# A change to a kernel

A Trainium2 kernel in raw Bass. Each change is traced through the code before it is run; then its result is given, and at the end why.

## The inputs

From the reference program:

~~~python
kernel_name = 'mk_xattn_ffn_d1_seqx_r4_99e47b'
~~~

The reference program's inputs, by name, type and shape:

~~~text
x: float32 [8, 512, 256]
ctx_512: float32 [8, 1024, 128]
L0_xattn_Wk: float32 [256, 256]
L0_xattn_bk: float32 [256]
L0_xattn_Wq: float32 [256, 256]
L0_xattn_bq: float32 [256]
L0_xattn_Wv: float32 [256, 256]
L0_xattn_bv: float32 [256]
L0_xattn_Wck: float32 [128, 256]
L0_xattn_bck: float32 [256]
L0_xattn_Wcq: float32 [256, 256]
L0_xattn_bcq: float32 [256]
L0_xattn_Wcv: float32 [128, 256]
L0_xattn_bcv: float32 [256]
L0_xattn_Wp: float32 [256, 256]
L0_xattn_bp: float32 [256]
L0_ffn_gate_w: float32 [8, 256]
L0_ffn_ln_gamma: float32 [256]
L0_ffn_ln_beta: float32 [256]
L0_ffn_fc1s: float32 [8, 1024, 256]
L0_ffn_b1s: float32 [8, 1024]
L0_ffn_fc2s: float32 [8, 256, 1024]
L0_ffn_b2s: float32 [8, 256]
~~~

## The kernel

This version passes the check below. Parts that the changes do not touch are left out, as marked.

~~~python
import itertools
from collections import namedtuple
from contextlib import ExitStack
import concourse.bass as bass
from concourse import mybir
F32 = mybir.dt.float32
F32R = mybir.dt.float32r
BF16 = mybir.dt.bfloat16
I32 = mybir.dt.int32
U32 = mybir.dt.uint32
ALU = mybir.AluOpType
ACT = mybir.ActivationFunctionType
AX = mybir.AxisListType
P = 128
H, D = 16, 16
UH = 4
# ... lines 17 to 21 left out
SIDES = 2
SIDE = P // SIDES
MAX_ROWS = SIDE - SHIFT_ROWS
# ... lines 25 to 27 left out
LOWEST = -3e38
# ... lines 29 to 35 left out
SCORE_BANKS = 3
RING = 4
BANKS = SCORE_BANKS + RING
# ... lines 39 to 41 left out
PROJ_PIECES = ("proj0", "proj1")
# ... lines 43 to 45 left out
Q_COLS, K_COLS = 1024, 1536
# ... lines 47 to 78 left out
ALONE = PROLOGUE.index(("v", 0))
UNWEIGHTED = 2
WARM_UP = 6
PIECE_EVERY = 5
def piece_beside(a):
    n = ALONE + a // PIECE_EVERY
# ... lines 85 to 90 stand in the diff
def copies(names):
    return sum(is_copied(name) for name in names)
def prologue_piece(n):
    name, half = PROLOGUE[n]
    return Piece(name, half, 0, 0, n, copies([name for name, _ in PROLOGUE[:n + 1]]))
def earlier(b, first, count):
    n = count([name for name, _ in PROLOGUE])
    if not first:
        n = n + count([p[2] for p in pieces(True, False)]) + (b - 1) * count([p[2] for p in pieces(False, False)])
# ... lines 100 to 161 left out
    return turns[k], False
MAX_ORDER = [(kind, SIDES * pair + side, t, chunk)
             for pair in range(UH // SIDES) for t in range(4)
# ... lines 165 to 171 stand in the diff
    NT = T // P
    NC_T = TC // P
    E = w["fc1s"].shape[0]
    assert T == 512 and C == 2 * P and CC == P and NC_T == CROSS_IT and NT == SELF_ITS + 1
    with ExitStack() as stack:
        def sb(name, shape, dt=F32):
            return stack.enter_context(nc.sbuf_tensor(name, shape, dt))
        def ps(name, shape):
            return stack.enter_context(nc.psum_tensor(name, shape, F32))
        def sem(name):
            return stack.enter_context(nc.semaphore(name))
# ... lines 183 to 186 left out
        x_sb = sb("x_sb", [P, NT, C])
# ... lines 188 to 191 left out
        w_q = sb("w_q", [P, KT, C]); w_k = sb("w_k", [P, KT, C]); w_v = sb("w_v", [P, KT, C])
        w_cq = sb("w_cq", [P, KT, C]); w_p = sb("w_p", [P, KT, C])
        w_ck = sb("w_ck", [P, C]); w_cv = sb("w_cv", [P, C])
        bias = sb("bias", [P, 4, 2])
        bias_v = sb("bias_v", [P, 3, KT])
        bias_p = sb("bias_p", [P, C])
        gateT = sb("gateT", [P, KT, E])
        u_sb = sb("u_sb", [P, 2, T])
        y_sb = sb("y_sb", [P, NT, C])
# ... lines 201 to 208 stand in the diff
        mean_var = sb("mean_var", [P, 2, NT, 2])
        rstd = sb("rstd", [P, 2, NT])
        minus_half = sb("minus_half", [P, NT])
        ident = sb("ident", [P, P])
        causal = sb("causal", [P, T])
        masked = sb("masked", [P, 2, T], BF16)
        ones_row = sb("ones_row", [P, T])
# ... lines 216 to 220 left out
        bank_ps = ps("bank_ps", [P, BANKS, T])
        out_ps = ps("out_ps", [P, T])
        weights_in = sem("weights_in"); rest_in = sem("rest_in")
        consts = sem("consts")
        x_in = sem("x_in"); c_in = sem("c_in"); xr_in = sem("xr_in")
        stats_done = [sem("stats0_done"), sem("stats1_done")]
        mv_done = [sem("mv0_done"), sem("mv1_done")]
        rstd_step = [sem("rstd0_step"), sem("rstd1_step")]
        ln_done = [sem("ln0_done"), sem("ln1_done")]
        piece_full = sem("piece_full")
        copied = sem("copied"); proj_added = sem("proj_added")
# ... lines 232 to 248 left out
        y_part = sem("y_part"); y_done = sem("y_done")
        pool_set = sem("pool_set"); q_clear = sem("q_clear"); k_clear = sem("k_clear"); ones_set = sem("ones_set"); ones_in = sem("ones_in")
        xb_done = sem("xb_done")
# ... lines 252 to 258 stand in the diff
            return 2 * len(HALF_PIECES) * piece.of + len(HALF_PIECES) * piece.half + HALF_PIECES.index(piece.name)
        def freed(piece):
            if piece.name == "shift":
# ... lines 262 to 299 left out
        def _(sp):
            def load_tokens(n):
                sp.dma_start(x_sb[:], tokens(x, n)).then_inc(x_in, 16)
            def load_context(n):
                sp.dma_start(ctxT[:], ctx_in[n]).then_inc(c_in, 16)
# ... lines 305 to 330 left out
            def fill(slot, halves, scores=None):
                if scores is not None:
                    sp.wait_ge(scores_ready, scores)
                hf, at = slot // 2, slot % 2 * UH * D
# ... lines 335 to 337 left out
                for r in range(len(Q_PART)):
                    for side in range(SIDES):
                        rows = slice(SIDE * side + D * r, SIDE * side + D * r + D)
# ... lines 341 to 344 left out
            def fill_directly(slot, pair, of_q, landed):
                a, e = (0, Q_COLS) if of_q else (Q_COLS, Q_COLS + K_COLS)
                stack = q_stack if of_q else k_stack
                for r, part in enumerate(Q_PART if of_q else K_PART):
                    for side in range(SIDES):
                        at = D * (UH * slot + SIDES * pair + side)
# ... lines 351 to 353 left out
            def put_shift(slot, number):
# ... lines 355 to 358 left out
                rows = shift_dram[slot % 2].rearrange("t (h s n) -> s t h n", s=SIDES, n=Q_COLS)
# ... lines 360 to 362 left out
            def store_results(n, done):
                sp.wait_ge(expert_scores, done)
                sp.dma_start(tokens(z_rows, n), z_sb[:]).then_inc(z_out, 16)
                sp.wait_ge(base_done, done)
                sp.dma_start(tokens(out, n), x1[:]).then_inc(base_out, 16)
            def stored(batches):
                sp.wait_ge(z_out, 16 * batches)
                sp.wait_ge(base_out, 16 * batches)
            def load_residual(n):
                sp.dma_start(x1[:], tokens(x, n)).then_inc(xr_in, 16)
# ... lines 373 to 409 left out
            sp.wait_ge(*freed(prologue_piece(PROLOGUE.index(("qc", 0)))))
            fill_directly(0, 0, True, first_in[0])
            sp.wait_ge(*freed(prologue_piece(PROLOGUE.index(("kc1", 0)))))
# ... lines 413 to 421 left out
            for side in range(SIDES):
                rows = k_stack[SIDE * side + MAX_ROWS:SIDE * side + SIDE].rearrange("p s h n -> p (s h n)").bitcast(F32)
                sp.dma_start(rows.rearrange("p (c n) -> p c n", n=T),
                             ones_row[0:SHIFT_ROWS].unsqueeze(1).broadcast_to(
                                 [SHIFT_ROWS, UNITS * UH // SIDES * K_COLS // T, T])).then_inc(ones_in, 16)
            put_shift(0, 0)
            sp.wait_ge(*freed(prologue_piece(PROLOGUE.index(("y0T1", 0)))))
# ... lines 429 to 431 left out
            batch(0, True, False, True)
            for b in range(1, MORE):
                batch(b, False, False, True)
# ... lines 435 to 441 stand in the diff
        def self_span(t, at):
            return Span(t, t * P, 0, t * P, at, at + T - t * P)
        def score_spans(i):
# ... lines 445 to 448 left out
            return [self_span(SELF_ITS - 1, 0), self_span(SELF_ITS, T - (SELF_ITS - 1) * P)]
# ... lines 450 to 453 left out
        def _(pe):
            def score_pair(b, g, i, p, first, last):
# ... lines 456 to 458 left out
                for side in (1, 0):
                    turn = ("score", g, i, p, side)
                    bank_free(b, first, last, turn)
                    base, pair = head_place(2 * p + side)
# ... lines 463 to 483 left out
            def max_input(b, g, a, bank):
# ... lines 485 to 497 left out
                base, pair = head_place(h)
                return pe.matmul(bank[:, 0:n], q_stack[base:base + MAX_ROWS, g, pair, qc:qc + P],
                                 k_stack[base:base + MAX_ROWS, g, pair, k0:k0 + n], start=True, stop=True)
            def keep_array_busy(g, n):
                base = SIDE * (n % SIDES)
# ... lines 503 to 512 left out
            def piece(piece, bank):
# ... lines 514 to 538 left out
                elif name in ("y0T0", "y0T1"):
                    pe.wait_ge(ln_done[0], b + 1)
# ... lines 541 to 556 left out
            def bank_free(b, first, last, turn):
# ... lines 558 to 566 left out
                elif user[0] == "score":
                    _, g, i, p, side = user
# ... lines 569 to 571 left out
            def batch(b, first, last):
                for g in range(UNITS):
                    for i in range(ITS):
# ... lines 575 to 586 left out
                        for at in pieces_at(first, last, g, i):
# ... lines 588 to 590 left out
                            elif at[2] == "proj0":
                                pe.wait_ge(*freed(find_piece(b, first, last, "yT1")))
                            elif at[2] == "gate":
                                pe.wait_ge(*freed(find_piece(b, first, last, "zT1")))
# ... lines 595 to 601 left out
            def prologue_maxima(start, stop):
                for s in range(start, stop):
                    if s >= RING:
                        pe.wait_ge(max_done, s - RING + 1)
                    max_input(0, s // N_A, s % N_A, bank_ps[:, SCORE_BANKS + (s + RING_LEAD) % RING])\
                        .then_inc(maxin_ready, 1)
                    n = piece_beside(s)
                    if n is not None:
# ... lines 610 to 618 stand in the diff
                    pe.wait_ge(weights_in, LOADS)
                    pe.wait_ge(*freed(prologue_piece(n - 1)))
                if n >= BANKS:
                    pe.wait_ge(*freed(prologue_piece(n - BANKS)))
# ... lines 623 to 636 left out
            for i in range(ITS - BEHIND, ITS):
                values(B - 1, UNITS - 1, i)
            pe.wait_ge(exp_done, N_EXP * UNITS * B)
            for n, (name, _) in enumerate(EPILOGUE):
                if n >= SCORE_BANKS:
                    pe.wait_ge(*freed(epilogue_piece(B - 1, n - SCORE_BANKS)))
                if name == "proj0":
                    pe.wait_ge(*freed(epilogue_piece(B - 1, EPILOGUE.index(("yT1", 0)))))
# ... lines 645 to 650 stand in the diff
                u = UNITS * b + g
                columns = score_columns(i)
                if u > 0 or i >= PROB_BUFFERS:
# ... lines 654 to 667 left out
            def piece(piece, bank):
# ... lines 669 to 679 left out
                elif name in ("zT0", "zT1", "y0T0", "y0T1"):
                    dst = (y0T if name[0] == "y" else zT)[:, c, :]
                    nc.scalar.copy(dst, bank[:]).then_inc(copied, 1)
# ... lines 683 to 711 left out
            for n in range(len(PROLOGUE)):
                if n == UNWEIGHTED:
                    act.wait_ge(weights_in, LOADS)
                elif n == ALONE:
                    act.wait_ge(v_bias_done, 1)
                    act.wait_ge(consts, 3)
# ... lines 718 to 727 left out
        def _(dve):
            def maximum(b, g, a, bank):
# ... lines 730 to 734 left out
                dst = (chunk_max[:, h * NT + qt, chunk:chunk + 1] if kind == "cross"
                       else row_max[:, g % 2, h, 0, qt:qt + 1])
                dve.wait_ge(maxin_ready, N_A * u + a + 1)
                if kind == "cross":
                    nc.vector.tensor_reduce(dst, bank[:, 0:n], AX.X, ALU.max).then_inc(max_done, 1)
                else:
                    dve.sem_inc(diagonal_seen, 1)
                    nc.vector.tensor_tensor_reduce(masked[:, a % 2, 0:n], bank[:, 0:n], causal[:, T - n:T], 1.0, LOWEST,
                                                   ALU.add, ALU.max, dst).then_inc(max_done, 1)
            def finish_maxima(b, g):
                u = UNITS * b + g
                dve.wait_ge(max_done, N_A * u + N_A)
                nc.vector.tensor_reduce(row_max[:, g % 2, :, 1, :], chunk_max[:].rearrange("p (h t) c -> p h t c", h=UH),
                                        AX.X, ALU.max).then_inc(rowmax_done, 1)
            def tile_stats(which, row, t):
                return nc.vector.bn_stats(stats[:, which, t, :], row)
            def mean_and_var(which, count):
                dve.wait_ge(stats_done[which], count)
                nc.vector.memset(dve_idle[:], 0.0)
                for t in range(NT):
                    ag = nc.vector.bn_aggr(mean_var[:, which, t, :], stats[:, which, t, :])
                ag.then_inc(mv_done[which], 1)
            def norm_stats(which, rows, count):
                for t in range(NT):
# ... lines 759 to 764 stand in the diff
                if name in OUT_PIECES:
                    s = OUT_PIECES.index(name)
                    g = unit % UNITS
# ... lines 768 to 775 left out
                    nc.vector.tensor_tensor(y, sums[:, :, :, 0:D], rden[:, s].unsqueeze(3).broadcast_to([P, NT, UH, D]),
                                            ALU.mult).then_inc(y_part, 1)
                else:
                    c = PROJ_PIECES.index(name)
                    dve.wait_ge(xb_done, b + 1)
                    rows = x1[:, 2 * c:2 * c + 2, :].rearrange("p t c -> p (t c)")
                    nc.vector.tensor_tensor(rows, bank[:], rows, ALU.add).then_inc(proj_added, 1)
            def low_half(piece, bank):
                name, hf = piece.name, piece.half
                dve.wait_ge(high_done, number_of(piece) + 1)
                nc.vector.scalar_tensor_tensor(
                    out=parts_of(piece)[:, 1], in0=bank[:], scalar=bias[:, BIAS[name], hf:hf + 1],
                    in1=parts_of(piece)[:, 0], op0=ALU.add, op1=ALU.subtract).then_inc(low_done, 1)
            def low_shift(piece, bank):
                dve.wait_ge(shift_high, piece.unit + 1)
                nc.vector.scalar_tensor_tensor(
                    out=shift[:, 1, :], in0=bank[0:2 * UH * NT, 0:P], scalar=-1.0, in1=shift[:, 0, :],
                    op0=ALU.mult, op1=ALU.subtract).then_inc(shift_low, 1)
# ... lines 794 to 809 left out
            def batch(b, first, last, more):
                for g in range(UNITS):
                    for i in range(ITS):
# ... lines 813 to 822 left out
                        if (g, i) in TOKEN_STATS and more:
                            t = TOKEN_STATS[g, i]
                            dve.wait_ge(x_in, 16 * b + 48)
                            st = tile_stats(0, x_sb[:, t, :], t)
                            if t == NT - 1:
                                st.then_inc(stats_done[0], 1)
                                mean_and_var(0, b + 3)
                        if (g, i) in RESULT_STATS and not first:
                            t = RESULT_STATS[g, i]
                            dve.wait_ge(proj_added, 2 * b - 1 + t // 2)
                            st = tile_stats(1, x1[:, t, :], t)
                            if t == NT - 1:
                                st.then_inc(stats_done[1], 1)
                                mean_and_var(1, b)
                        if (g, i) == (0, 0) and first:
                            dve.wait_ge(x_in, 32)
                            norm_stats(0, lambda t: x_sb[:, t, :], 2)
            nc.vector.memset(ones_row[:], 1.0).then_inc(ones_set, 1)
# ... lines 841 to 851 stand in the diff
            for n in range(ALONE):
                piece(prologue_piece(n), prologue_bank(n))
            dve.wait_ge(rest_in, REST)
            nc.vector.tensor_tensor(bias_v[:, 2, :], bias_v[:, 0, :], bias_v[:, 1, :], ALU.add).then_inc(v_bias_done, 1)
            for s in range(LEAD):
                maximum(0, s // N_A, s % N_A, bank_ps[:, SCORE_BANKS + (s + RING_LEAD) % RING])
# ... lines 858 to 864 left out
            for b in range(1, MORE):
                batch(b, False, False, True)
            batch(MORE, False, False, False)
# ... lines 868 to 876 stand in the diff
            def hold():
                c = next(idle)
                nc.gpsimd.tensor_tensor(pool_idle[:, c:c + 1], pool_idle[:, 0:1], pool_idle[:, 0:1], ALU.add)
            def deviation(which, count):
                pool.wait_ge(mv_done[which], count)
                hold()
                nc.gpsimd.tensor_scalar(rstd[:, which], mean_var[:, which, :, 1], EPS, None, ALU.add)\
                    .then_inc(rstd_step[which], 1)
                pool.wait_ge(rstd_step[which], 2 * count - 1)
                nc.gpsimd.tensor_tensor(rstd[:, which], rstd[:, which], minus_half[:], ALU.pow)\
                    .then_inc(rstd_step[which], 1)
            def normalize(which, dst, src, count):
                deviation(which, count)
                pool.wait_ge(rstd_step[which], 2 * count)
                hold()
                for t in range(NT):
                    nz = nc.gpsimd.tensor_scalar(dst(t), src(t), mean_var[:, which, t, 0:1], rstd[:, which, t:t + 1],
                                                 ALU.subtract, ALU.mult)
                nz.then_inc(ln_done[which], 1)
            def residual(n):
                pool.wait_ge(xr_in, 16 * n + 16)
                for t in range(NT):
# ... lines 899 to 905 stand in the diff
                g = piece.unit % UNITS
                y = y_sb[:, :, g * UH * D:(g + 1) * UH * D]
                pool.wait_ge(*freed(piece))
                nc.gpsimd.tensor_tensor(y, y, y_add[:].rearrange("p t h d -> p t (h d)"), ALU.add).then_inc(y_done, 1)
            def split_halves(piece):
# ... lines 911 to 916 left out
                nc.gpsimd.tensor_tensor(parts[:, 1, a:e], parts[:, 1, a:e].bitcast(F32), parts[:, 0, a:e].bitcast(F32),
                                        ALU.subtract).then_inc(split_done, 1)
# ... lines 919 to 949 left out
            nc.gpsimd.memset(pool_idle[:], 0.0).then_inc(pool_set, 1)
            pool.wait_ge(pool_set, 1)
            nc.gpsimd.affine_select(out=ident[:], in_=ident[:], compare_op=ALU.not_equal, fill=1.0, base=0,
                                    pattern=[[-1, P]], channel_multiplier=1).then_inc(consts, 1)
            nc.gpsimd.affine_select(out=causal[:, T - P:T], in_=causal[:, T - P:T], compare_op=ALU.is_ge, fill=NEG,
                                    base=0, pattern=[[-1, P]], channel_multiplier=1).then_inc(consts, 1)
            nc.gpsimd.memset(k_stack[:, 0].bitcast(F32), 0.0).then_inc(k_clear, 1)
            deviation(0, 1)
            pool.wait_ge(ln_done[0], 1)
            nc.gpsimd.memset(k_stack[:, 1:4].bitcast(F32), 0.0).then_inc(k_clear, 1)
            nc.gpsimd.memset(v_self[:], 1.0)
            nc.gpsimd.memset(v_cross[:], 1.0).then_inc(consts, 1)
            batch(0, True, False, True)
            for b in range(1, MORE):
                batch(b, False, False, True)
            batch(MORE, False, False, False)
            batch(B - 1, False, True, False)
# ... lines 967 to 976 stand in the diff
    assert C == 2 * P and K == 512
    TESTS = 3
    ROUNDS = 13
    TILE_STEP = 4
    z_flat = z_rows.rearrange("b t c -> (b t) c")
    out_flat = out.rearrange("b t c -> (b t) c")
    with ExitStack() as stack:
        def sb(name, shape, dt=F32):
            return stack.enter_context(nc.sbuf_tensor(name, shape, dt))
        def ps(name, shape):
            return stack.enter_context(nc.psum_tensor(name, shape, F32))
        def sem(name):
            return stack.enter_context(nc.semaphore(name))
# ... lines 990 to 993 left out
        rows = sb("rows", [P, NT, W_ROW])
# ... lines 995 to 999 left out
        stats = sb("ff_stats", [P, NT, 6]); mean_var = sb("ff_mv", [P, NT, 2]); rstd = sb("ff_rstd", [P, NT])
# ... lines 1001 to 1003 left out
        ones = sb("ones", [P, P], BF16); upto = sb("upto", [P, P], BF16)
        iota = sb("iota", [P, P], BF16)
        token = sb("token", [P, 2, TILES], BF16)
        low = sb("low", [P, E]); levels = sb("levels", [P, 1 + TESTS, E]); steps = sb("steps", [P, 1 + TESTS, E])
# ... lines 1008 to 1019 stand in the diff
        index_next = sb("index_next", [P, NT], I32); index = sb("index", [P, NT], I32)
# ... lines 1021 to 1028 stand in the diff
        tested = sem("tested"); counted = sem("counted"); round_step = sem("round_step")
        route = sem("route"); route_ps = sem("route_ps")
# ... lines 1031 to 1037 stand in the diff
        o_full = sem("o_full"); o_biased = sem("o_biased"); o_done = sem("o_done")
        added = sem("added")
        block = stack.enter_context(nc.Block())
        @block.sync
        def _(sp):
# ... lines 1043 to 1046 left out
            def load_b2(e):
                sp.dma_start(b2[:], w["b2s"][bass.ds(e, 1), :].broadcast_to([P, C])).then_inc(b2_in, 16)
# ... lines 1049 to 1066 left out
        def _(pe):
# ... lines 1068 to 1075 left out
            def list_products(e, tiles=range(TILES)):
                for t in tiles:
                    pe.wait_ge(onehot_ready, TILES * e + t + 1)
# ... lines 1079 to 1081 left out
            def expert(e, last):
# ... lines 1083 to 1096 left out
                for t in range(NT):
# ... lines 1098 to 1100 left out
                    if t >= 2:
                        pe.wait_ge(o_biased, NT * e + t - 1)
                    for f in range(FT):
# ... lines 1104 to 1127 stand in the diff
                expert(e, e == E - 1)
        @block.scalar
        def _(act):
# ... lines 1131 to 1140 left out
        def _(dve):
            def item_y(e, k):
                dve.wait_ge(item_full, KT * e + k + 1)
                nc.vector.tensor_scalar(yT[:, k, :], transpose_ps[:, k], gamma[:, k:k + 1], beta[:, k:k + 1],
                                        ALU.mult, ALU.add).then_inc(item_free, 1)
            def list_head(e):
# ... lines 1147 to 1176 stand in the diff
                        dve.wait_ge(onehot_used, TILES * e + t - ONEHOTS + 1)
                    nc.vector.tensor_scalar(onehot[:, t % ONEHOTS], iota[:], e_row[:, t:t + 1], None, ALU.is_equal)\
                        .then_inc(onehot_ready, 1)
            def list_tail(e):
                dve.wait_ge(onehot_used, TILES * e + TILES)
                nc.vector.tensor_copy(e_list[:], list_ps[:, 0:2 * NT]).then_inc(list_full, 1)
                dve.wait_ge(list_full, 2 * e + 1)
                if e > 0:
                    dve.wait_ge(expert_set, e)
                nc.vector.scalar_tensor_tensor(out=index_next[:], in0=e_list[:, 0:NT], scalar=float(P),
# ... lines 1187 to 1194 stand in the diff
                nc.vector.memset(dve_idle[:], 0.0)
                for t in range(NT):
                    ag = nc.vector.bn_aggr(mean_var[:, t, :], stats[:, t, :])
                ag.then_inc(mv_done, 1)
            def normalize(e):
                dve.wait_ge(rstd_step, 2 * e + 2)
                for t in range(NT):
                    nz = nc.vector.tensor_scalar(y[:, t, :], rows[:, t, 0:C], mean_var[:, t, 0:1], rstd[:, t:t + 1],
                                                 ALU.subtract, ALU.mult)
                nz.then_inc(y_done, 1)
# ... lines 1205 to 1211 stand in the diff
            def expert(e, last):
                for f in range(FT):
                    if not last:
# ... lines 1215 to 1222 left out
                for t in range(NT):
# ... lines 1224 to 1226 left out
                    nc.vector.tensor_tensor(o[:, t, :], o_ps[:, t % 2, 0:C], b2[:], ALU.add).then_inc(o_biased, 1)
# ... lines 1228 to 1235 left out
            flat = lambda tile: tile[:].rearrange("p e t -> p (e t)")
            wide = lambda tile: tile[:].unsqueeze(2).broadcast_to([P, E, TILES])
# ... lines 1238 to 1243 left out
            init.then_inc(round_step, 1)
            for r in range(ROUNDS):
                dve.wait_ge(round_step, 4 * r + 1)
# ... lines 1247 to 1251 left out
                nc.vector.tensor_reduce(counts[:, 1:, :].rearrange("p n e -> p (n e)"),
                                        reached_ps.rearrange("p (n t) -> p n t", t=TILE_STEP), AX.X, ALU.add)\
                    .then_inc(round_step, 1)
                dve.wait_ge(round_step, 4 * r + 2)
                nc.vector.scalar_tensor_tensor(out=passed[:], in0=counts[:], scalar=K - 0.5, in1=levels[:],
                                               op0=ALU.is_ge, op1=ALU.mult).then_inc(round_step, 1)
                dve.wait_ge(round_step, 4 * r + 3)
# ... lines 1259 to 1300 stand in the diff
            list_head(1)
            norm_stats(0)
            normalize(0)
# ... lines 1304 to 1306 left out
            for e in range(E):
                expert(e, e == E - 1)
        @block.gpsimd
        def _(pool):
            idle = itertools.cycle(range(1, 17))
            def hold():
                c = next(idle)
                nc.gpsimd.tensor_tensor(pool_idle[:, c:c + 1], pool_idle[:, 0:1], pool_idle[:, 0:1], ALU.add)
            def gather(e):
                pool.wait_ge(list_full, 2 * e + 2)
                if e > 0:
                    pool.wait_ge(expert_set, e)
                hold()
                for t in range(NT):
# ... lines 1321 to 1327 stand in the diff
                nc.gpsimd.tensor_scalar(rstd[:], mean_var[:, :, 1], EPS, None, ALU.add).then_inc(rstd_step, 1)
                pool.wait_ge(rstd_step, 2 * e + 1)
                nc.gpsimd.tensor_tensor(rstd[:], rstd[:], minus_half[:], ALU.pow).then_inc(rstd_step, 1)
            def scatter(e):
                for t in range(NT):
                    pool.wait_ge(o_done, NT * e + t + 1)
                    hold()
                    pool.indirect_dma_start(
                        out=out_flat, out_offset=bass.IndirectOffsetOnAxis(ap=index[:, t:t + 1].bitcast(U32), axis=0),
                        in_=o[:, t, :], in_offset=None, compute_op=ALU.add).then_inc(added, 16)
# ... lines 1338 to 1364 stand in the diff
NORM_AT = 0
# ... lines 1366 to 1372 stand in the diff
    from concourse.bass_utils import run_bass_kernel_spmd
    nc = bacc.Bacc("TRN2", target_bir_lowering=False, num_devices=1)
    arrays, ins, w = {}, {}, {}
# ... lines 1376 to 1388 left out
    shape = inputs["x"].shape
    out = nc.dram_tensor("out", shape, F32, kind="ExternalOutput").ap()
# ... lines 1391 to 1393 left out
def program(nc, x, ctx_in, w, out, z_rows=None):
    B, T, C = x.shape
    E = w["fc1s"].shape[0]
    if z_rows is None:
# ... lines 1398 to 1403 stand in the diff
~~~

## The check

Each version is built for the chip and then run in the instruction-level simulator with its race detector on. The run must end, and the outputs must be finite and agree with the reference within bounds. A version can fail by a data race, a semaphore race, a deadlock, NaN or inf, wrong values, a read of memory that it has not written, or a refusal by the build. The simulator fills memory that was never written with NaN and refuses most reads of bytes that still belong to an earlier tile. The race detector takes semaphore waits and drains, with what follows from them, as order. Queue order serves between TensorE's matmuls and transposes, except in the row-tile case below; on another engine it does not order a compute instruction's write after an earlier compute instruction's read, whatever the distance. It also counts as data races, when nothing orders them, two engines on one PSUM bank and 32-partition quadrant, reads included; two matmuls from different row tiles of one tiling mode into one bank and quadrant; and two Pool instructions in which different Q7 cores both read or both write the same 16 partitions, the cores being counted from each operand's start partition. A wait on an engine's compute instruction covers its earlier compute instructions. Most reads of SBUF or PSUM bytes last written under another tensor's name are refused, padding included.

## Change 1, to the kernel above

~~~diff
--- before.py
+++ after.py
@@ -85,6 +85,7 @@
     return n if a >= 0 and a % PIECE_EVERY == 0 and n < len(PROLOGUE) - 1 else None
 EPILOGUE = (("out_cross", 0), ("out_self", 0), ("yT0", 0), ("yT1", 0), ("proj0", 0), ("proj1", 0), ("zT0", 0),
             ("zT1", 0), ("gate", 0))
+MEANWHILE = {"out_self": 1, "yT1": 1, "proj1": 4, "zT1": 1}
 def is_copied(name):
     return not (name in COL or name == "shift" or name in OUT_PIECES or name in PROJ_PIECES)
 Piece = namedtuple("Piece", "name half of unit number copies")
@@ -165,7 +166,7 @@
              for kind, chunk in (("cross", 0), ("cross", 1), ("self", 0)) for side in range(SIDES)]
 def head_place(h):
     return SIDE * (h % SIDES), h // SIDES
-def attention(nc, x, ctx_in, w, z_rows, out, parts_dram, shift_dram, s_all):
+def attention(nc, x, ctx_in, w, z_rows, out, parts_dram, shift_dram, s_all, x1, z_sb, z_out, base_out):
     B, T, C = x.shape
     CC, TC = ctx_in.shape[1:]
     KT = C // P
@@ -201,8 +202,6 @@
         y_add = sb("y_add", [P, NT, UH, D])
         rden = sb("rden", [P, 2, NT, UH])
         yT = sb("yT", [P, KT, T])
-        x1 = sb("x1", [P, NT, C])
-        z_sb = sb("z_sb", [P, NT, C + E])
         zT = sb("zT", [P, KT, T])
         th = sb("th", [P, NT, E])
         stats = sb("stats", [P, 2, NT, 6])
@@ -252,7 +251,6 @@
         v_bias_done = sem("v_bias_done")
         expert_scores = sem("expert_scores")
         base_done = sem("base_done")
-        z_out = sem("z_out"); base_out = sem("base_out")
         MORE = B - 2
         block = stack.enter_context(nc.Block())
         def number_of(piece):
@@ -435,7 +433,6 @@
             batch(MORE, False, False, False)
             batch(B - 1, False, True, False)
             store_results(B - 1, B)
-            stored(B)
         Span = namedtuple("Span", "tile keys queries q0 at end")
         def cross_span(t):
             return Span(t, T + t * P, T, 0, 0, T)
@@ -610,9 +607,11 @@
                         if n >= ALONE + SCORE_BANKS:
                             pe.wait_ge(*freed(prologue_piece(n - SCORE_BANKS)))
                         piece(prologue_piece(n), prologue_bank(n))
+            def multiply_ones(times):
+                for _ in range(times):
+                    pe.matmul(bank_ps[:, BANKS - 1], ones_row[:, 0:P], ones_row[:], start=True, stop=True)
             pe.wait_ge(ones_set, 1)
-            for n in range(WARM_UP):
-                pe.matmul(bank_ps[:, BANKS - 1], ones_row[:, 0:P], ones_row[:], start=True, stop=True)
+            multiply_ones(WARM_UP)
             pe.wait_ge(consts, 1)
             for n in range(ALONE):
                 if n == UNWEIGHTED:
@@ -645,6 +644,8 @@
                 elif name == "gate":
                     pe.wait_ge(*freed(epilogue_piece(B - 1, EPILOGUE.index(("zT1", 0)))))
                 piece(epilogue_piece(B - 1, n), epilogue_bank(n))
+                if name in MEANWHILE:
+                    multiply_ones(MEANWHILE[name])
         @block.scalar
         def _(act):
             def exp_pair(b, g, i, p):
@@ -759,6 +760,12 @@
                     st = tile_stats(which, rows(t), t)
                 st.then_inc(stats_done[which], 1)
                 mean_and_var(which, count)
+            def normalize(which, dst, src, count):
+                dve.wait_ge(rstd_step[which], 2 * count)
+                for t in range(NT):
+                    nz = nc.vector.tensor_scalar(dst(t), src(t), mean_var[:, which, t, 0:1], rstd[:, which, t:t + 1],
+                                                 ALU.subtract, ALU.mult)
+                nz.then_inc(ln_done[which], 1)
             def added(piece, bank):
                 name, b, unit = piece.name, piece.of, piece.unit
                 dve.wait_ge(piece_full, piece.number + 1)
@@ -841,11 +848,7 @@
             nc.vector.memset(q_stack[:, 0].bitcast(F32), 0.0).then_inc(q_clear, 1)
             dve.wait_ge(x_in, 16)
             norm_stats(0, lambda t: x_sb[:, t, :], 1)
-            dve.wait_ge(rstd_step[0], 2)
-            for t in range(NT):
-                nz = nc.vector.tensor_scalar(x_sb[:, t, :], x_sb[:, t, :], mean_var[:, 0, t, 0:1], rstd[:, 0, t:t + 1],
-                                             ALU.subtract, ALU.mult)
-            nz.then_inc(ln_done[0], 1)
+            normalize(0, lambda t: x_sb[:, t, :], lambda t: x_sb[:, t, :], 1)
             nc.vector.memset(q_stack[:, 1:4].bitcast(F32), 0.0).then_inc(q_clear, 1)
             dve.wait_ge(weights_in, LOADS)
             dve.wait_ge(consts, 2)
@@ -868,9 +871,15 @@
             batch(B - 1, False, True, False)
             for n, (name, _) in enumerate(EPILOGUE):
                 piece(epilogue_piece(B - 1, n), epilogue_bank(n))
+                if name in PROJ_PIECES:
+                    c = PROJ_PIECES.index(name)
+                    dve.wait_ge(proj_added, 2 * B - 1 + c)
+                    tile_stats(1, x1[:, 2 * c, :], 2 * c)
+                    st = tile_stats(1, x1[:, 2 * c + 1, :], 2 * c + 1)
                 if name == "proj1":
-                    dve.wait_ge(proj_added, 2 * B)
-                    norm_stats(1, lambda t: x1[:, t, :], B)
+                    st.then_inc(stats_done[1], 1)
+                    mean_and_var(1, B)
+                    normalize(1, lambda t: z_sb[:, t, 0:C], lambda t: x1[:, t, :], B)
         @block.gpsimd
         def _(pool):
             idle = itertools.cycle(range(1, 17))
@@ -899,7 +908,10 @@
                     xb = nc.gpsimd.tensor_tensor(x1[:, t, :], x1[:, t, :], bias_p[:], ALU.add)
                 xb.then_inc(xb_done, 1)
             def second_norm(n):
-                normalize(1, lambda t: z_sb[:, t, 0:C], lambda t: x1[:, t, :], n + 1)
+                if n < B - 1:
+                    normalize(1, lambda t: z_sb[:, t, 0:C], lambda t: x1[:, t, :], n + 1)
+                else:
+                    deviation(1, n + 1)
                 pool.wait_ge(ln_done[1], n + 1)
                 nc.gpsimd.tensor_tensor(x1[:], x1[:], z_sb[:, :, 0:C], ALU.add).then_inc(base_done, 1)
             def add_heads(piece):
@@ -967,10 +979,11 @@
             add_heads(epilogue_piece(B - 1, EPILOGUE.index(("out_self", 0))))
             residual(B - 1)
             second_norm(B - 1)
-def feed_forward(nc, w, z_rows, out, s_all):
+def feed_forward(nc, w, z_rows, out, s_all, z_out, base_out):
     E, C, F = w["fc1s"].shape
     NTOK = z_rows.shape[0] * z_rows.shape[1]
     W_ROW = z_rows.shape[2]
+    BATCHES = z_rows.shape[0]
     K = NTOK // E
     TILES = NTOK // P
     KT, FT, NT = C // P, F // P, K // P
@@ -1008,12 +1021,14 @@
         counts = sb("counts", [P, 1 + TESTS, E]); passed = sb("passed", [P, 1 + TESTS, E])
         reached = sb("reached", [P, TESTS, E, TILES], BF16)
         count = sb("count", [P, E])
+        warm = sb("warm", [P, 512], BF16); minus_ones = sb("minus_ones", [P, P], BF16)
+        chunk_from = sb("chunk_from", [P, NT + 1]); e_at = sb("e_at", [P, NT + 1, TILES]); e_sum = sb("e_sum", [P, TILES])
         above = sb("above", [P, E, TILES], BF16); tied = sb("tied", [P, E, TILES], BF16)
         chosen = sb("chosen", [P, E, TILES], BF16)
         not_first = sb("not_first", [P, E, TILES]); scan = sb("scan", [P, E, TILES])
         place = sb("place", [P, E, TILES]); tmp = sb("tmp", [P, E, TILES])
-        room = sb("room", [P, E]); thr = sb("thr", [P, E])
-        e_place = sb("e_place", [P, TILES]); e_col = sb("e_col", [P, 4, TILES]); e_row = sb("e_row", [P, TILES])
+        room = sb("room", [P, E])
+        e_col = sb("e_col", [P, 4, TILES]); e_row = sb("e_row", [P, TILES])
         onehot = sb("onehot", [P, ONEHOTS, P], BF16)
         e_rhs = sb("e_rhs", [P, TILES, 2, NT], BF16)
         e_list = sb("e_list", [P, 2 * NT])
@@ -1021,8 +1036,10 @@
         h_ps = ps("h_ps", [P, 2, K])
         o_ps = ps("o_ps", [P, 2, 512])
         transpose_ps = ps("transpose_ps", [P, 2, 512])
-        count_ps = ps("count_ps", [P, 2, E * TILES])
+        count_ps = ps("count_ps", [P, E * TILES])
         list_ps = ps("list_ps", [P, 512])
+        ahead_ps = o_ps[:, 0, 0:E * TILES]
+        above_ps = o_ps[:, 1, 0:E * TILES]
         reached_ps = h_ps[:, 0, 0:TESTS * E * TILE_STEP]
         w1_in = sem("w1_in"); w2_in = sem("w2_in"); b2_in = sem("b2_in"); small_in = sem("small_in")
         consts = sem("ff_consts"); pool_set = sem("ff_pool_set")
@@ -1031,7 +1048,7 @@
         item_full = sem("item_full"); item_free = sem("item_free")
         list_step = sem("list_step"); onehot_ready = sem("onehot_ready"); onehot_used = sem("onehot_used")
         list_full = sem("list_full")
-        rows_in = sem("rows_in"); stats_done = sem("ff_stats_done"); mv_done = sem("ff_mv_done")
+        rows_in = [sem(f"rows{t}_in") for t in range(NT)]; stats_done = sem("ff_stats_done"); mv_done = sem("ff_mv_done")
         rstd_step = sem("ff_rstd_step"); y_done = sem("ff_y_done")
         expert_set = sem("expert_set")
         h_full = sem("h_full"); h_done = sem("h_done")
@@ -1104,24 +1121,29 @@
                         mm = pe.matmul(o_ps[:, t % 2, 0:C], h[:, f, t * P:(t + 1) * P], w2T[:, f, :],
                                        start=f == 0, stop=f == FT - 1)
                     mm.then_inc(o_full, 1)
-            pe.wait_ge(consts, 3)
+            def multiply_ones(times):
+                for _ in range(times):
+                    pe.matmul(transpose_ps[:, 0], ones[:], warm[:], start=True, stop=True)
+            pe.wait_ge(pool_set, 1)
             for r in range(ROUNDS):
                 pe.wait_ge(tested, r + 1)
                 for t in range(0, TILES, TILE_STEP):
                     mm = pe.matmul(reached_ps, ones[:], reached[:, :, :, t:t + TILE_STEP], start=t == 0,
                                    stop=t == TILES - TILE_STEP)
                 mm.then_inc(counted, 1)
-            pe.wait_ge(route, 2)
-            pe.matmul(count_ps[:, 0, :], ones[:], above[:].rearrange("p e t -> p (e t)"), start=True, stop=True)\
+                multiply_ones(ONES_PER_ROUND)
+            pe.wait_ge(consts, 3)
+            pe.wait_ge(route, 1)
+            pe.matmul(above_ps, ones[:], above[:].rearrange("p e t -> p (e t)"), start=True, stop=True)\
                 .then_inc(route_ps, 1)
-            pe.wait_ge(route, 4)
-            for n, tile in enumerate((tied, chosen)):
+            for tile, step in ((tied, 2), (chosen, CHOSEN_STEP)):
                 flat = tile[:].rearrange("p e t -> p (e t)")
-                if n:
-                    pe.wait_ge(route, CHOSEN_STEP)
-                pe.matmul(count_ps[:, 0, :], upto[:], flat, start=True, stop=True)
-                pe.matmul(count_ps[:, 1, :], ones[:], flat, start=True, stop=True).then_inc(route_ps, 1)
+                pe.wait_ge(route, step)
+                pe.matmul(count_ps[:], ones[:], flat, start=True, stop=True).then_inc(route_ps, 1)
+                pe.matmul(ahead_ps, upto[:], flat, start=True, stop=False)
+                pe.matmul(ahead_ps, minus_ones[:], flat, start=False, stop=True).then_inc(route_ps, 1)
             list_products(0)
+            multiply_ones(ONES_BEFORE_ITEMS)
             for k in range(KT):
                 item_y(0, k)
             for e in range(E):
@@ -1147,30 +1169,23 @@
                 s = LIST_STEPS * e
                 if e > 0:
                     dve.wait_ge(list_full, 2 * e)
-                nc.vector.tensor_copy(e_place[:], place[:, e, :])\
+                at = place[:, e, :]
+                nc.vector.tensor_tensor(e_at[:], at.unsqueeze(1).broadcast_to([P, NT + 1, TILES]),
+                                        chunk_from[:].unsqueeze(2).broadcast_to([P, NT + 1, TILES]), ALU.is_ge)\
                     .then_inc(list_step, 1)
                 dve.wait_ge(list_step, s + 1)
-                for c in range(1, NT):
-                    st = nc.vector.tensor_scalar(e_col[:, c, :], e_place[:], c * P - 0.5, None, ALU.is_ge)
+                nc.vector.tensor_reduce(e_sum[:], e_at[:, 1:NT, :].rearrange("p c t -> p t c"), AX.X, ALU.add)\
+                    .then_inc(list_step, 1)
+                nc.vector.tensor_tensor(e_col[:], e_at[:, 0:NT, :], e_at[:, 1:NT + 1, :], ALU.subtract).then_inc(list_step, 1)
+                dve.wait_ge(list_step, s + 2)
+                nc.vector.scalar_tensor_tensor(out=e_row[:], in0=e_sum[:], scalar=-float(P), in1=at,
+                                               op0=ALU.mult, op1=ALU.add).then_inc(list_step, 1)
+                dve.wait_ge(list_step, s + 3)
+                for v in range(2):
+                    st = nc.vector.tensor_tensor(e_rhs[:, :, v, :], e_col[:].rearrange("p c t -> p t c"),
+                                                 token[:, v, :].unsqueeze(2).broadcast_to([P, TILES, NT]), ALU.mult)
                 st.then_inc(list_step, 1)
-                dve.wait_ge(list_step, s + 2)
-                nc.vector.tensor_scalar(e_col[:, 0, :], e_place[:], -0.5, None, ALU.is_ge)
-                nc.vector.scalar_tensor_tensor(out=e_row[:], in0=e_col[:, 1, :], scalar=-float(P), in1=e_place[:],
-                                               op0=ALU.mult, op1=ALU.add).then_inc(list_step, 1)
-                for c in range(2, NT):
-                    dve.wait_ge(list_step, s + c + 1)
-                    nc.vector.scalar_tensor_tensor(out=e_row[:], in0=e_col[:, c, :], scalar=-float(P), in1=e_row[:],
-                                                   op0=ALU.mult, op1=ALU.add).then_inc(list_step, 1)
-                dve.wait_ge(list_step, s + NT + 1)
-                for c in range(NT - 1):
-                    st = nc.vector.tensor_tensor(e_col[:, c, :], e_col[:, c, :], e_col[:, c + 1, :], ALU.subtract)\
-                        .then_inc(list_step, 1)
-                    dve.wait_ge(list_step, s + NT + 2 + c)
-                for v in range(2):
-                    for c in range(NT):
-                        st = nc.vector.tensor_tensor(e_rhs[:, :, v, c], e_col[:, c, :], token[:, v, :], ALU.mult)
-                st.then_inc(list_step, 1)
-                dve.wait_ge(list_step, s + 2 * NT + 1)
+                dve.wait_ge(list_step, s + LIST_STEPS)
             def onehots(e, tiles=range(TILES)):
                 for t in tiles:
                     if e > 0 or t >= ONEHOTS:
@@ -1187,8 +1202,8 @@
                                                in1=e_list[:, NT:2 * NT], op0=ALU.mult, op1=ALU.add)\
                     .then_inc(list_full, 1)
             def norm_stats(e):
-                dve.wait_ge(rows_in, 16 * NT * (e + 1))
                 for t in range(NT):
+                    dve.wait_ge(rows_in[t], 16 * e + 16)
                     st = nc.vector.bn_stats(stats[:, t, :], rows[:, t, 0:C])
                 st.then_inc(stats_done, 1)
                 dve.wait_ge(stats_done, e + 1)
@@ -1205,7 +1220,8 @@
             def take_over(e):
                 if e > 0:
                     dve.wait_ge(added, 16 * NT * e)
-                dve.wait_ge(rows_in, 16 * NT * (e + 1))
+                for t in range(NT):
+                    dve.wait_ge(rows_in[t], 16 * e + 16)
                 nc.vector.tensor_copy(index[:], index_next[:])
                 nc.vector.tensor_copy(weight[:], rows[:, :, C + e])\
                     .then_inc(expert_set, 1)
@@ -1259,42 +1275,34 @@
                 nc.vector.tensor_reduce(low[:], passed[:].rearrange("p n e -> p e n"), AX.X, ALU.max)\
                     .then_inc(round_step, 1)
                 dve.wait_ge(round_step, 4 * r + 4)
-                nc.vector.tensor_tensor(levels[:], low[:].unsqueeze(1).broadcast_to([P, 1 + TESTS, E]), steps[:],
-                                        ALU.add).then_inc(round_step, 1)
-            nc.vector.tensor_copy(thr[:], low[:]).then_inc(route, 1)
-            dve.wait_ge(route, 1)
-            nc.vector.tensor_tensor(above[:], s_all[:], wide(thr), ALU.is_gt).then_inc(route, 1)
-            nc.vector.tensor_tensor(tied[:], s_all[:], wide(thr), ALU.is_equal).then_inc(route, 1)
+                if r < ROUNDS - 1:
+                    nc.vector.tensor_tensor(levels[:], low[:].unsqueeze(1).broadcast_to([P, 1 + TESTS, E]), steps[:],
+                                            ALU.add).then_inc(round_step, 1)
+            nc.vector.tensor_tensor(above[:], s_all[:], wide(low), ALU.is_gt).then_inc(route, 1)
+            nc.vector.tensor_tensor(tied[:], s_all[:], wide(low), ALU.is_equal).then_inc(route, 1)
             dve.wait_ge(route_ps, 1)
-            nc.vector.tensor_reduce(count[:], count_ps[:, 0, :].rearrange("p (e t) -> p e t", e=E), AX.X, ALU.add)\
+            nc.vector.tensor_reduce(count[:], above_ps.rearrange("p (e t) -> p e t", e=E), AX.X, ALU.add)\
                 .then_inc(route, 1)
-            dve.wait_ge(route, 4)
+            dve.wait_ge(route, 3)
             nc.vector.tensor_scalar(room[:], count[:], -1.0, float(K), ALU.mult, ALU.add).then_inc(route, 1)
-            nc.vector.memset(not_first[:], 1.0).then_inc(route, 1)
-            dve.wait_ge(route, 6)
-            nc.vector.memset(not_first[:, :, 0:1], 0.0).then_inc(route, 1)
-            dve.wait_ge(route, 7)
+            dve.wait_ge(consts, 3)
             def ranks(step, n):
                 dve.wait_ge(route_ps, n)
-                nc.vector.tensor_tensor_scan(flat(scan), flat(not_first), count_ps[:, 1, :], 0.0, ALU.mult, ALU.add)\
+                nc.vector.tensor_tensor_scan(flat(scan), flat(not_first), count_ps[:], 0.0, ALU.mult, ALU.add)\
                     .then_inc(route, 1)
                 dve.wait_ge(route, step + 1)
-                nc.vector.tensor_tensor(flat(tmp), flat(scan), count_ps[:, 1, :], ALU.subtract).then_inc(route, 1)
+                dve.wait_ge(route_ps, n + 1)
+                nc.vector.tensor_tensor(flat(place), flat(scan), ahead_ps, ALU.add).then_inc(route, 1)
                 dve.wait_ge(route, step + 2)
-                nc.vector.tensor_tensor(flat(place), flat(tmp), count_ps[:, 0, :], ALU.add).then_inc(route, 1)
-                dve.wait_ge(route, step + 3)
-            ranks(7, 2)
+            ranks(4, 2)
             nc.vector.tensor_tensor(tmp[:], place[:], wide(room), ALU.is_le).then_inc(route, 1)
-            dve.wait_ge(route, 11)
+            dve.wait_ge(route, 7)
             nc.vector.tensor_tensor(tmp[:], tmp[:], tied[:], ALU.mult).then_inc(route, 1)
+            dve.wait_ge(route, 8)
+            nc.vector.tensor_tensor(chosen[:], tmp[:], above[:], ALU.add).then_inc(route, 1)
+            ranks(CHOSEN_STEP, 4)
+            nc.vector.tensor_tensor(place[:], place[:], chosen[:], ALU.mult).then_inc(route, 1)
             dve.wait_ge(route, 12)
-            nc.vector.tensor_tensor(chosen[:], tmp[:], above[:], ALU.add).then_inc(route, 1)
-            ranks(CHOSEN_STEP, 3)
-            nc.vector.tensor_tensor(tmp[:], place[:], chosen[:], ALU.mult).then_inc(route, 1)
-            dve.wait_ge(route, 17)
-            nc.vector.tensor_scalar(place[:], tmp[:], -1.0, None, ALU.add).then_inc(route, 1)
-            dve.wait_ge(route, 18)
-            dve.wait_ge(consts, 3)
             list_head(0)
             onehots(0)
             list_tail(0)
@@ -1321,7 +1329,7 @@
                     pool.indirect_dma_start(
                         out=rows[:, t, :], out_offset=None, in_=z_flat,
                         in_offset=bass.IndirectOffsetOnAxis(ap=index_next[:, t:t + 1].bitcast(U32), axis=0))\
-                        .then_inc(rows_in, 16)
+                        .then_inc(rows_in[t], 16)
             def reciprocal_deviation(e):
                 pool.wait_ge(mv_done, e + 1)
                 hold()
@@ -1338,27 +1346,38 @@
             nc.gpsimd.memset(ident[:], 0.0)
             nc.gpsimd.memset(ones[:], 1.0)
             nc.gpsimd.memset(upto[:], 1.0)
+            nc.gpsimd.memset(warm[:], 1.0)
             nc.gpsimd.memset(minus_half[:], -0.5)
             nc.gpsimd.memset(pool_idle[:], 0.0).then_inc(pool_set, 1)
             pool.wait_ge(pool_set, 1)
+            nc.gpsimd.memset(minus_ones[:], -1.0)
+            for c in range(NT):
+                nc.gpsimd.memset(chunk_from[:, c:c + 1], c * P + 0.5)
+            nc.gpsimd.memset(chunk_from[:, NT:NT + 1], -LOWEST)
+            nc.gpsimd.memset(not_first[:, :, 1:TILES], 1.0)
+            nc.gpsimd.memset(not_first[:, :, 0:1], 0.0)
             nc.gpsimd.affine_select(out=ident[:], in_=ident[:], compare_op=ALU.not_equal, fill=1.0, base=0,
                                     pattern=[[-1, P]], channel_multiplier=1).then_inc(consts, 1)
             nc.gpsimd.affine_select(out=upto[:], in_=upto[:], compare_op=ALU.is_ge, fill=0.0, base=0,
                                     pattern=[[1, P]], channel_multiplier=-1).then_inc(consts, 1)
-            nc.gpsimd.iota(iota[:], pattern=[[1, P]], base=0, channel_multiplier=0, allow_small_or_imprecise_dtypes=True)
+            nc.gpsimd.iota(iota[:], pattern=[[1, P]], base=1, channel_multiplier=0, allow_small_or_imprecise_dtypes=True)
             nc.gpsimd.iota(token[:, 0, :], pattern=[[1, TILES]], base=0, channel_multiplier=0,
                            allow_small_or_imprecise_dtypes=True)
             nc.gpsimd.iota(token[:, 1, :], pattern=[[0, TILES]], base=0, channel_multiplier=1,
                            allow_small_or_imprecise_dtypes=True).then_inc(consts, 1)
+            pool.wait_ge(z_out, 16 * BATCHES)
             gather(0)
             reciprocal_deviation(0)
+            pool.wait_ge(base_out, 16 * BATCHES)
             for e in range(E - 1):
                 gather(e + 1)
                 reciprocal_deviation(e + 1)
                 scatter(e)
             scatter(E - 1)
             pool.wait_ge(added, 16 * NT * E)
-CHOSEN_STEP = 13
+CHOSEN_STEP = 9
+ONES_PER_ROUND = 4
+ONES_BEFORE_ITEMS = 32
 ONEHOTS = 12
 LIST_ITEMS = 6
 TAKE_OVER_AT = 4
@@ -1366,7 +1385,7 @@
 def list_tiles(f, tiles=32):
     each = -(-tiles // LIST_ITEMS)
     return range(min(f * each, tiles), min((f + 1) * each, tiles))
-LIST_STEPS = 2 * 4 + 1
+LIST_STEPS = 5
 def kernel(**inputs):
     import numpy as np
     import concourse.bacc as bacc
@@ -1398,6 +1417,11 @@
         z_rows = nc.dram_tensor("z_rows", (B, T, C + E), F32).ap()
     parts_dram = nc.dram_tensor("parts_dram", (2, 2, P, Q_COLS + K_COLS), F32).ap()
     shift_dram = nc.dram_tensor("shift_dram", (2, SHIFT_ROWS, UH * Q_COLS), F32).ap()
-    with nc.sbuf_tensor("s_all", [P, E, B * T // P], F32) as s_all:
-        attention(nc, x, ctx_in, w, z_rows, out, parts_dram, shift_dram, s_all)
-        feed_forward(nc, w, z_rows, out, s_all)
+    with ExitStack() as stack:
+        s_all = stack.enter_context(nc.sbuf_tensor("s_all", [P, E, B * T // P], F32))
+        x1 = stack.enter_context(nc.sbuf_tensor("x1", [P, T // P, C], F32))
+        z_sb = stack.enter_context(nc.sbuf_tensor("z_sb", [P, T // P, C + E], F32))
+        z_out = stack.enter_context(nc.semaphore("z_out"))
+        base_out = stack.enter_context(nc.semaphore("base_out"))
+        attention(nc, x, ctx_in, w, z_rows, out, parts_dram, shift_dram, s_all, x1, z_sb, z_out, base_out)
+        feed_forward(nc, w, z_rows, out, s_all, z_out, base_out)
~~~

### Trace

1. Hunks in order.
 - `MEANWHILE` table.
 - `attention` takes `x1`, `z_sb`, `z_out`, `base_out`; their local allocations go.
 - `stored(B)` leaves the end of the SP stream.
 - `multiply_ones` on `bank_ps[:, 6]`, for warm-up and in the epilogue.
 - DVE `normalize`; epilogue statistics split over proj0 and proj1; Pool's last `second_norm` calls only `deviation` in place of `normalize`.
 - `feed_forward`: new `warm`, `minus_ones`, `chunk_from`, `e_at`, `e_sum`; `thr` and `e_place` go; `count_ps` halves; `ahead_ps` and `above_ps` are views of `o_ps`.
 - `rows_in` becomes one semaphore per tile.
 - PE routing products, `list_head`, `ranks`, Pool constants, one-based `iota`, new waits on `z_out` and `base_out`, constants 9 and 5.
 - The allocations move into `program`.

2. Does dropping `stored(B)` leave a DMA unordered? The last stores read `z_sb` and `x1`, which now live outside both stacks, so `feed_forward` tensors cannot take their bytes. Readers of `z_rows` are the gathers, behind `pool.wait_ge(z_out, 16 * BATCHES)`. Each batch adds 16, so with 8 batches only the full 128 meets the wait, and an early engine of one DMA cannot stand in for another. Writers of `out` are the scatters; the first comes after `pool.wait_ge(base_out, 16 * BATCHES)`. Both stores are covered.

3. Epilogue matmuls write bank 6. Is a reader of that bank still active? Apart from the warm-up matmuls, the printed users of ring banks 3 to 6 are prologue pieces and maxima. PE has passed `pe.wait_ge(exp_done, N_EXP * UNITS * B)`; those exponentials depend on scores whose shift comes from the maxima, so the DVE maximum reads precede. Epilogue pieces wait on `n - SCORE_BANKS`, a rotation of three. The bank choice of in-batch pieces is left out, so it is not guessed. `ones_row` was written by DVE and waited through `ones_set`. No printed line conflicts.

4. Epilogue statistics. At proj0, c=0: wait `proj_added` 2B-1, tiles 0 and 1. At proj1, c=1: wait 2B, tiles 2 and 3; `st` is tile 3, whose increment brings `stats_done[1]` to B. Could tile 0 overwrite `stats` that an earlier `bn_aggr` still reads? The awaited `proj_added` increment is a later DVE instruction, so it covers that read.

5. DVE `normalize(1, ..., B)`: `rstd_step[1]` reaches 2B from Pool's `deviation(1, B)`, itself behind `mv_done[1]` at B, so `mean_var` and `rstd` are ordered. Writing `z_sb` must follow its older readers. Pool's read of `z_sb` for batch B-2 precedes `xb_done` B, which DVE waits for in `added`. The old store is behind the SP line before `load_residual`; that call is left out, though `stored` waits on both outputs, and `xr_in` then reaches DVE through `xb_done`.

6. Does `ln_done[1]` with two incrementing engines make a semaphore race? Pool supplies 1 to B-1; DVE supplies B only after Pool's last `rstd_step`, which follows them in time. A single order exists. For deadlock: Pool goes `add_heads`, `residual`, `second_norm`; DVE has finished out_self, proj0 and proj1 when it waits, so Pool can proceed.

7. Rounds. `round_step` goes 4r+1 to 4r+4 and the levels write gives 4r+5. At r=12 the levels write is skipped, after the wait for 52 that covers `low`. `above` and `tied` then read `low` safely. PE waits `pool_set` 1, which follows the `ones` and `warm` memsets. Its filler writes `transpose_ps[:, 0]`, whose DVE readers come only after `item_full`.

8. Route counts. above 1, tied 2, count 3, room 4. `ranks(4, 2)`: scan 5, place 6. tmp 7, tmp 8, chosen 9, equal to `CHOSEN_STEP`. `ranks(9, 4)`: scan 10, place 11, masked place 12, then wait 12. PE's `route_ps`: above 1; tied 2 and 3; chosen 4 and 5. The waits n=2, 3 and 4, 5 agree. `room` at 4 is covered by the wait for 6.

9. PSUM. `above_ps` is the second `o_ps` bank, `ahead_ps` the first, `count_ps` elsewhere: DVE reading count while PE writes tied products touches different banks. The chosen products overwrite only after route 9, later than both earlier reads. `count_ps` is 8*32 floats, 1 KiB. If the allocator packs, `list_ps` could share its bank. The list products wait for `onehot_ready`, after every `count_ps` read, and only 8 columns are used, so either layout is safe. `ahead_ps` opens with `start=True` and adds `minus_ones` with `start=False`; the Trainium skill's PSUM page says the second adds where the first set the bits.

10. Values. scan is the inclusive tile total; `ahead` is the in-tile prefix minus the tile total; their sum is the one-based rank. `minus_ones` and `not_first` precede the `consts` increments, and PE and DVE both wait for 3. Masked place is 0 when not chosen. Rank 128: only 0.5 is passed, e_sum 0, row 128, chunk 0. Rank 129: e_sum 1, row 1, chunk 1. Rank 512: e_sum 3, row 128, chunk 3. Rank 0 gives no chunk, and the last threshold, 3e38, is never reached. `iota` with base 1 holds 1 to 128, exact in BF16.

11. `list_step` for e=0: e_at 1, e_sum 2, e_col 3, e_row 4, e_rhs 5. e_row waits 2, e_rhs waits 3, the tail waits 5 = `LIST_STEPS`. For e=1 the base is 5, and `list_full` 2 covers old uses of `e_row` and `e_rhs`. Shapes: `e_rhs[:, :, v, :]` is [P,32,4], both inputs alike; all operands start at partition 0.

12. `rows_in[t]` gets one 16 per expert; `norm_stats` and `take_over` wait 16e+16. A per-tile count cannot be met by a different tile's DMA.

13. Pool memsets: columns of `chunk_from` and both parts of `not_first` are disjoint, all from partition 0, so each Q7 core keeps its own partitions. Every new tensor is written before reading.

14. Space: `x1` (4096 bytes) and `z_sb` (about 4224) stay live, and the new tiles add about 2 KiB; the total cannot be formed from printed lines.

15. Nothing found fails. The riskiest new access is the final store left in flight across the two blocks, closed by the `z_out` and `base_out` waits on Pool. The remaining doubts are the unseen bank choice of in-batch pieces and the space sum. The forecast is a pass.

Verdict before the run: it passes the check (chance of passing: 82 in 100).

### Result

The version passed the check. It also gave the right result on a Trainium2 chip.

## Why change 1 passed

A near version failed with a data race:

~~~text
PsumBankConflict: PSUM bank conflict (core 0): PE WRITE(count_ps) and the earlier DVE READ(count_ps) both use PSUM bank 6, partitions 0-31, and nothing orders them: the earlier instruction is DVE instruction #2527 and engine PE is only synchronized with DVE instructions through #2526.
Prior Instruction I-22165 : DVE TensorReduce wait:S[route_ps]>=1 out=[dt.float32@count_set:[[8, 128], [1, 8]]] in=[dt.float32@count_ps_set:[[512, 128], [32, 8], [1, 32]]] op=AluOpType.add axis=AxisListType.X  update:S[route]++1
[cut]
~~~

From that version to this one:

~~~diff
--- before.py
+++ after.py
@@ -1037,7 +1037,8 @@
         o_ps = ps("o_ps", [P, 2, 512])
         transpose_ps = ps("transpose_ps", [P, 2, 512])
-        count_ps = ps("count_ps", [P, 2, E * TILES])
+        count_ps = ps("count_ps", [P, E * TILES])
         list_ps = ps("list_ps", [P, 512])
         ahead_ps = o_ps[:, 0, 0:E * TILES]
+        above_ps = o_ps[:, 1, 0:E * TILES]
         reached_ps = h_ps[:, 0, 0:TESTS * E * TILE_STEP]
         w1_in = sem("w1_in"); w2_in = sem("w2_in"); b2_in = sem("b2_in"); small_in = sem("small_in")
@@ -1134,10 +1135,10 @@
             pe.wait_ge(consts, 3)
             pe.wait_ge(route, 1)
-            pe.matmul(count_ps[:, 0, :], ones[:], above[:].rearrange("p e t -> p (e t)"), start=True, stop=True)\
+            pe.matmul(above_ps, ones[:], above[:].rearrange("p e t -> p (e t)"), start=True, stop=True)\
                 .then_inc(route_ps, 1)
             for tile, step in ((tied, 2), (chosen, CHOSEN_STEP)):
                 flat = tile[:].rearrange("p e t -> p (e t)")
                 pe.wait_ge(route, step)
-                pe.matmul(count_ps[:, 1, :], ones[:], flat, start=True, stop=True).then_inc(route_ps, 1)
+                pe.matmul(count_ps[:], ones[:], flat, start=True, stop=True).then_inc(route_ps, 1)
                 pe.matmul(ahead_ps, upto[:], flat, start=True, stop=False)
                 pe.matmul(ahead_ps, minus_ones[:], flat, start=False, stop=True).then_inc(route_ps, 1)
@@ -1281,5 +1282,5 @@
             nc.vector.tensor_tensor(tied[:], s_all[:], wide(low), ALU.is_equal).then_inc(route, 1)
             dve.wait_ge(route_ps, 1)
-            nc.vector.tensor_reduce(count[:], count_ps[:, 0, :].rearrange("p (e t) -> p e t", e=E), AX.X, ALU.add)\
+            nc.vector.tensor_reduce(count[:], above_ps.rearrange("p (e t) -> p e t", e=E), AX.X, ALU.add)\
                 .then_inc(route, 1)
             dve.wait_ge(route, 3)
@@ -1288,5 +1289,5 @@
             def ranks(step, n):
                 dve.wait_ge(route_ps, n)
-                nc.vector.tensor_tensor_scan(flat(scan), flat(not_first), count_ps[:, 1, :], 0.0, ALU.mult, ALU.add)\
+                nc.vector.tensor_tensor_scan(flat(scan), flat(not_first), count_ps[:], 0.0, ALU.mult, ALU.add)\
                     .then_inc(route, 1)
                 dve.wait_ge(route, step + 1)
~~~

The easiest place to break is the count of `above`. PE waits only for `route` 1 and 2 (`above` and `tied` written) before the `tied` products, while DVE's reduce of that count is `route` 3, so nothing orders them. The kernel before this change waited `pe.wait_ge(route, 4)`, and 4 was then the reduce itself.

What keeps the version right is `above_ps = o_ps[:, 1, 0:E * TILES]`: the reduce reads the second `o_ps` bank, while the `tied` products write `count_ps` and `ahead_ps`, which is `o_ps[:, 0, ...]`. No bank is shared.

The near version kept both counts in `count_ps`, `[P, 2, E * TILES]`: 2 × 256 floats, 2 KiB, one bank. The reduce read half 0 while PE wrote half 1. The message names that pair: PE's write of `count_ps` and DVE TensorReduce I-22165, bank 6, with PE synchronized only through #2526 (likely the write of `tied`), one instruction before the reduce, #2527.

The deciding rule, in the message and on the PSUM skill page, is that two engines on one bank and quadrant must be ordered. The page adds that disjoint columns do not help, and reports a hardware error and wrong data for this. The near version on a chip: not run.

The trace in hindsight. Step 9 decided it: it put `above_ps`, `ahead_ps` and `count_ps` in separate banks and saw the reduce overlap the tied products harmlessly. Step 8's route and `route_ps` counts recount correctly, as do steps 7, 10 and 11. Step 3 rested on the left-out bank choice of in-batch pieces, and step 5 partly on the left-out call of `load_residual`; step 14 could not form the space total. The pass settles that the space suffices and that the race detector found no conflict in either place. The right result on a chip is one further run.

To carry over. When a change lowers a semaphore wait so that PE starts sooner, list the reads the old wait also covered, and check that the new PE writes share no PSUM bank and quadrant with them, disjoint columns included.
